# A change to a kernel

A Trainium2 kernel in raw Bass for eight cores. Each change is traced through the code before it is run; then its result is given, and at the end why.

## The inputs

From the reference program:

~~~python
kernel_name = 'mk_hybrid_d1_jaxref_1024_02ed6e'
~~~

The reference program's inputs, by name, type and shape, before any split over the cores:

~~~text
L0_attn_a_x: float32 [16, 2048, 1024]
L0_attn_a_Wq: float32 [1024, 1024]
L0_attn_a_bq: float32 [1024]
L0_attn_a_Wk: float32 [1024, 1024]
L0_attn_a_bk: float32 [1024]
L0_attn_a_Wv: float32 [1024, 1024]
L0_attn_a_bv: float32 [1024]
L0_attn_a_Wo: float32 [1024, 1024]
L0_attn_b_Wq: float32 [1024, 1024]
L0_attn_b_Wk: float32 [1024, 1024]
L0_attn_b_Wv: float32 [1024, 1024]
L0_attn_b_Wo: float32 [1024, 1024]
L0_attn_b_bo: float32 [1024]
L0_ffn_Wp1: float32 [1024, 128]
L0_ffn_bp1: float32 [128]
L0_ffn_Wp2: float32 [128, 8]
L0_ffn_bp2: float32 [8]
L0_ffn_W1: float32 [8, 1024, 2048]
L0_ffn_b1: float32 [8, 2048]
L0_ffn_W2: float32 [8, 2048, 1024]
L0_ffn_b2: float32 [8, 1024]
L0_ffn_Wo: float32 [1024, 1024]
L0_ffn_bo: float32 [1024]
~~~

## The kernel

This version passes the check below. Parts that the changes do not touch are left out, as marked.

~~~python
import numpy as np
from contextlib import ExitStack
import concourse.bass as bass
import concourse.mybir as mybir
from concourse.bass_utils import run_bass_kernel_spmd
from concourse.bass_core_rust import IndirectOffsetOnAxis
F32 = mybir.dt.float32
BF16 = mybir.dt.bfloat16
I32 = mybir.dt.int32
ALU = mybir.AluOpType
AX = mybir.AxisListType
AF = mybir.ActivationFunctionType
B, S, D = 16, 2048, 1024
H, HD = 16, 64
NSEQ = 2
NT = S // 128
NG = S // 512
NCH = D // 128
FF = 2048
NFC = FF // 128
NEXP, NAV = 8, 128
INV_SCALE_A = 1.0 / 32.0
SCALE_B = float(64 ** -0.25)
EPS_LN = 1e-5
EPS_B = 1e-6
TWO_PI_HI = float(np.float32(2 * np.pi))
TWO_PI_LO = float(2 * np.pi - np.float64(np.float32(2 * np.pi)))
KB = 1024
SEMS = (
    "const",
    "frq",
    "tab",
    "sin",
    "ld0", "ld1", "ld2", "ld3", "ld4", "ld5", "ld6", "ld7",
    "sd0", "sd1", "sd2", "sd3",
    "lns",
    "lnr",
    "lna",
    "lnv",
    "ldp",
    "bos",
    "tr",
    "tra",
    "trd",
    "wk0", "wk1", "wv0", "wv1", "wq0", "wq1", "wo0", "wo1", "bk", "bq", "bv", "bo",
    "kmm",
    "kev",
    "pmm",
    "pt1",
    "shf",
    "rope",
    "ones",
    "wks", "wr0", "wr1",
    "vmm",
    "vev",
    "qmm",
    "qev",
    "st",
    "ex",
    "pvh",
    "pv",
    "nev",
    "nrm",
    "om",
    "res",
    "xl",
    "rl0", "rl1", "rl2", "rl3", "bo3",
    "rpe",
    "rac",
    "rdv",
    "rpl",
    "g10", "g11", "g12", "g13", "g14", "g15", "g16", "g17",
    "g20", "g21", "g22", "g23", "g24", "g25", "g26", "g27",
    "gb1", "gb2",
    "hm",
    "hev",
    "rm",
    "rev",
    "prep",
    "padd",
    "bq_",
    "bk_",
    "bv_",
    "qsm",
    "qex",
    "qn",
    "qt",
    "qte",
    "kst",
    "kex",
    "vcp",
    "ks",
    "ksd",
    "ctx",
    "cne",
    "att",
    "aev",
    "az",
)
class Table:
    def __init__(self):
        self.at = {}
        self.n = {}
        self.known = False
    def again(self):
        self.n = {}
        self.known = True
    def N(self, sem, key=None, by=1):
        self.n[sem] = self.n.get(sem, 0) + by
        if key is not None:
            self.at[sem, key] = self.n[sem]
        return by
    def V(self, sem, key):
        return self.at[sem, key] if self.known else self.at.get((sem, key), 1)
    def last(self, sem):
        return self.n[sem]
def emit(nc, T):
    N, V, last = T.N, T.V, T.last
    es = ExitStack()
    xin = nc.dram_tensor("xin", [NSEQ, S, D], F32, kind="ExternalInput")
    yout = nc.dram_tensor("yout", [NSEQ, S, D], F32, kind="ExternalOutput")
    xs = nc.dram_tensor("xs", [NSEQ, S, D], F32, kind="Internal")
    wks = nc.dram_tensor("wks", [128, NCH, D], BF16, kind="Internal")
# ... lines 124 to 133 left out
    ]:
        dr[name] = nc.dram_tensor(name, shape, F32, kind="ExternalInput")
    sm = {name: es.enter_context(nc.semaphore(name)) for name in SEMS}
    place = [16512]
    def sb(name, shape, dt=F32):
        n = 4 if dt in (F32, I32) else 2
        for k in shape[1:]:
            n *= k
        t = nc.alloc_sbuf_tensor_at(name, shape, dt, offset=place[0])
        place[0] += (n + 31) // 32 * 32
        assert place[0] <= nc.sbuf_usable_end, name
        return t
# ... lines 146 to 162 left out
    def put(off, name, shape, dt=F32):
        place[0] = area + int(off * KB)
        return sb(name, shape, dt)
    w_v = put(0, "a_wv", [128, NCH, D], BF16)
    w_q = put(16, "a_wq", [128, NCH, D], BF16)
    w_o = put(32, "a_wo", [128, NCH, D], BF16)
# ... lines 169 to 215 left out
    F_ = {1: layer(1, (0, 64), (136, 48), 32, 96, (152, 112), 120, 128, 132, 160, 192),
# ... lines 217 to 236 left out
    R_ = {(1, 0): router_place("a", 180, 184), (1, 1): router_place("f1", 200, 196),
# ... lines 238 to 262 left out
    def extra(j):
        return (j - 9) // 2 if j in (9, 11, 13, 15) else None
    def b_slot(k):
        return (k + 4) % 6
    wide = [es.enter_context(nc.psum_tensor(f"wide{i}", [128, 2, 512], F32)) for i in range(2)]
    bank = [es.enter_context(nc.psum_tensor(f"bank{i}", [128, 512], F32)) for i in range(4, 8)]
    half = [wide[0][:, 0, :], wide[0][:, 1, :], wide[1][:, 0, :], wide[1][:, 1, :]] + [b[:] for b in bank]
    def flip(i):
        return half[i].bitcast(BF16).rearrange("p (c t) -> p c t", c=NCH)
    def dsrc(n, s):
        return {"a": xin, "f": xs, "b": xs}[PH[n]][s]
    def ddst(n, s):
        return yout[s] if n == len(PH) - 1 else xs[s]
    def rows(ap, t):
        return ap[t * 128:(t + 1) * 128, :]
    PH = ("a", "f", "b", "f")
    def flip_at(s, ci):
        if ci < 24 and ci % (2 + s) == 2 * s:
            return 8 * s + (4 + ci // 2, (ci - 2) // 3)[s]
        return None
    def stats_at(s, ci):
        t0 = 4 if s == 0 else 8
        tt = flip_at(s, ci)
        return ([t0, t0 + 1] if ci == 0 else []) + ([tt + 2] if tt is not None and tt + 2 < NT else [])
    def ln_buf(s, t):
        return t % 4 if s == 0 else 1 if t < 8 else 1 + t % 2
    def o_buf(s, t):
        return 0 if t < 12 else ((0, 2, 3, 0), (0, 1, 2, 3))[s][t - 12]
    def ln_sem(s, t):
        return "lnv" if s == 1 and t < 8 else "lna"
    def pool_init(g):
# ... lines 294 to 296 left out
        g.memset(sels[:], 0.0).then_inc(sm["const"], N("const"))
        g.wait_ge(sm["const"], last("const"))
        g.affine_select(out=ident[:], in_=ident[:], compare_op=ALU.not_equal,
                        fill=1.0, base=0, pattern=[[-1, 128]], channel_multiplier=1)
# ... lines 301 to 321 left out
        ins = g.iota(grid[:], pattern=[[128, NFC]], base=0, channel_multiplier=1,
               allow_small_or_imprecise_dtypes=True)
        ins.then_inc(sm["const"], N("const"))
        for b in range(NG):
            g.wait_ge(sm["const"], last("const"))
            g.memset(poff[32 * b:32 * b + 32, :], float(512 * b)).then_inc(sm["const"], N("const"))
        g.wait_ge(sm["const"], last("const"))
        f3 = frow[:].rearrange("p (b i) -> p b i", b=NG)
        for i in range(32):
            ins = g.memset(f3[:, :, i], float(np.float32(10000.0 ** (-i / 32.0))))
        ins.then_inc(sm["const"], N("const", "all"))
    def place(key):
        return 8 + key[1] if key[0] == 3 and key[1] < 4 else key[-1] % 8
    def pool_rstd(g, key):
        i = place(key)
        g.wait_ge(sm["lns"], V("lns", key))
        g.tensor_scalar(rn[:, i, 0:1], mv[:, i, 1:2], EPS_LN, None, ALU.add).then_inc(sm["lnr"], N("lnr"))
        g.wait_ge(sm["lnr"], last("lnr"))
        g.tensor_tensor(rn[:, i, 0:1], rn[:, i, 0:1], mhalf[:, 0:1], ALU.pow).then_inc(sm["lnr"], N("lnr"))
        g.wait_ge(sm["lnr"], last("lnr"))
        g.tensor_scalar(rn[:, i, 1:2], mv[:, i, 0:1], rn[:, i, 0:1], -1.0, ALU.mult, ALU.mult
                        ).then_inc(sm["lnr"], N("lnr", key))
    def load_w(g, n, nm, dst, src):
        for hf in range(2):
            g.dma_start(dst[:, hf * 4:hf * 4 + 4, :],
                        src.rearrange("(c p) j -> p c j", p=128)[:, hf * 4:hf * 4 + 4, :]
                        ).then_inc(sm[f"{nm}{hf}"], N(f"{nm}{hf}", n, 16))
    def pool_attn_a(g, n):
        load_w(g, n, "wk", w_k, dr["aWkT"])
        load_w(g, n, "wq", w_q, dr["aWqT"])
        load_w(g, n, "wv", w_v, dr["aWvT"])
        load_w(g, n, "wo", w_o, dr["aWoT"])
        for s in range(NSEQ):
            if s > 0:
                g.wait_ge(sm["nrm"], V("nrm", (s - 1, NG * NCH - 1)))
            g.dma_start(bv_bc[:], dr["abv"][0:1, :].partition_broadcast(128)).then_inc(sm["bv"], N("bv", (n, s), 16))
            if s == 0:
                for tt in range(4):
                    pool_rstd(g, (n, s, tt))
            for g_ in range(NG):
                if s == 1 and g_ == 1:
                    pool_router_ones(g, 1, 0)
                for c in range(NCH):
                    for tt in stats_at(s, g_ * 8 + c):
                        pool_rstd(g, (n, s, tt))
                    pool_cos(g, "kev", (s, "k", g_, c), c, g_)
                if s == 1 and g_ == 1:
                    pool_router(g, 1, 0)
            for c in range(NCH):
                pool_cos(g, "kev", (s, "q", 0, c), c, 0)
            g.wait_ge(sm["pmm"], V("pmm", (s, "k", NG - 1, NCH - 1)))
            if s == 0:
                g.wait_ge(sm["wks"], V("wks", n))
            g.memset(v_sb[:, 0:6, :, 64:128], 1.0).then_inc(sm["ones"], N("ones", s))
            if s == 1:
                g.wait_ge(sm["rdv"], V("rdv", (1, 0, "idx")))
                g.wait_ge(sm["vmm"], V("vmm", (s, NG * 8 - 1)))
                gather_w1(g, 1, 0, range(0, 4))
            for g_ in range(1, NG):
                for c in range(NCH):
                    pool_cos(g, "qev", (s, "q", g_, c), c, g_)
            if s == 0:
                for t in range(8):
                    pool_rstd(g, (n, 1, t))
            else:
                g.wait_ge(sm["qmm"], V("qmm", (s, "q", NG - 1, NCH - 1)))
                for k in range(4):
                    pool_rstd(g, (1, k))
                    gather_w1(g, 1, 0, range(4 + k, 5 + k))
                gather_w2(g, 1, 0, range(0, 8))
    def pool_cos(g, sem, key, c, g_):
        g.wait_ge(sm[sem], V(sem, key))
        prev = before_chunk(key, 2)
        if prev:
            g.wait_ge(sm["rope"], V("rope", prev))
        g.tensor_tensor(rt1[:, c % 2, :], raw[:, c % 2, :], cos_t[:, g_ * 512:(g_ + 1) * 512], ALU.mult
                        ).then_inc(sm["pt1"], N("pt1", key))
    CHUNKS = [(s, k, g_, c) for s in range(NSEQ) for k, g_ in
              [("k", 0), ("k", 1), ("k", 2), ("k", 3), ("q", 0), ("q", 1), ("q", 2), ("q", 3)]
              for c in range(NCH)]
    def before_chunk(key, by):
        i = CHUNKS.index(key) - by
        return CHUNKS[i] if i >= 0 else None
    def gather_w1(g, n, s, cs):
        for c in cs:
            g.indirect_dma_start(F_[n].w1[s][:, c, :], None, dr["fW1"][:],
                                 IndirectOffsetOnAxis(idxw1[:, s, c:c + 1], 0)
                                 ).then_inc(sm[f"g1{c}"], N(f"g1{c}", (n, s), 16))
            if c == NCH - 1:
                g.indirect_dma_start(b1f[:, s, :], None, dr["fb1r"][:], IndirectOffsetOnAxis(idxb[:, s:s + 1], 0)
                                     ).then_inc(sm["gb1"], N("gb1", (n, s), 16))
    def gather_w2(g, n, s, cs):
        for c in cs:
            if c >= 8:
                g.wait_ge(sm[f"g2{c % 8}"], V(f"g2{c % 8}", (n, s, c - 8)))
            g.indirect_dma_start(F_[n].w2[s][c // 8][:, c % 8, :], None, dr["fW2"][:],
                                 IndirectOffsetOnAxis(idxw2[:, s, c:c + 1], 0)
                                 ).then_inc(sm[f"g2{c % 8}"], N(f"g2{c % 8}", (n, s, c), 16))
            if c == NFC - 1:
                g.indirect_dma_start(b2f[:, s, :], None, dr["fb2r"][:], IndirectOffsetOnAxis(idxb[:, s:s + 1], 0)
                                     ).then_inc(sm["gb2"], N("gb2", (n, s), 16))
    def pool_router_ones(g, n, s):
        g.wait_ge(sm["rl3"], V("rl3", (n, s)))
        g.memset(R_[n, s].ones[:], 1.0).then_inc(sm["rpl"], N("rpl", (n, s, "ones")))
    def pool_router(g, n, s):
        r = R_[n, s]
        g.wait_ge(sm["rdv"], V("rdv", (n, s, "var")))
        g.tensor_tensor(r.var[:], r.var[:], mhalf[:, 0:1], ALU.pow).then_inc(sm["rpl"], N("rpl", (n, s, "rstd")))
# ... lines 430 to 511 left out
    def pool_program(g):
        pool_init(g)
        pool_attn_a(g, 0)
        pool_ffn(g, 1)
        pool_attn_b(g, 2)
        pool_ffn(g, 3)
    stores = [0]
    def load_x(sy, n, key, sem, dst, s, t):
        sy.dma_start(dst, rows(dsrc(n, s), t)).then_inc(sm[sem], N(sem, key, 16))
    def store_x(sy, n, key, src, s, t):
        i = stores[0] % 4
        if stores[0] >= 4:
            sy.wait_ge(sm[f"sd{i}"], last(f"sd{i}"))
        T.at["slot", key] = i
        sy.dma_start(rows(ddst(n, s), t), src).then_inc(sm[f"sd{i}"], N(f"sd{i}", key, 16))
        stores[0] += 1
    def stored(sy, key):
        i = T.at.get(("slot", key), 0)
        sy.wait_ge(sm[f"sd{i}"], V(f"sd{i}", key))
    def all_stored(sy):
        for i in range(4):
            sy.wait_ge(sm[f"sd{i}"], last(f"sd{i}"))
    def load_kv(sy, s, t):
        b = ln_buf(s, t)
        load_x(sy, 0, (0, s, t), f"ld{b}", x_buf[b], s, t)
    def load_o(sy, s, t):
        b = o_buf(s, t)
        load_x(sy, 0, (0, "o", s, t), f"ld{b}", x_buf[b], s, t)
    def store_o(sy, s, t):
        sy.wait_ge(sm["res"], V("res", (0, s, t, 1)))
        store_x(sy, 0, (0, s, t), x_buf[o_buf(s, t)], s, t)
    def load_router(sy, n, s):
        r = R_[n, s]
        sy.dma_start(r.xl[:], xs[s, S - 1:S, :].rearrange("o (c p) -> p (o c)", p=128),
                     allow_slow_non_contiguous=True).then_inc(sm["xl"], N("xl", (n, s), 16))
        sy.dma_start(r.wp1[:], dr["fWp1"].rearrange("(c p) f -> p c f", p=128)
                     ).then_inc(sm["rl0"], N("rl0", (n, s), 16))
        sy.dma_start(r.bp1[:], dr["fbp1"][:]).then_inc(sm["rl1"], N("rl1", (n, s), 16))
        sy.dma_start(r.wp2[:], dr["fWp2"][:]).then_inc(sm["rl2"], N("rl2", (n, s), 16))
        sy.dma_start(r.bp2[:], dr["fbp2"][0:1, :].partition_broadcast(128)
                     ).then_inc(sm["rl3"], N("rl3", (n, s), 16))
    def sp_attn_a(sy, n):
# ... lines 554 to 563 left out
        for s in range(NSEQ):
# ... lines 565 to 582 left out
            if s == 0:
# ... lines 584 to 602 left out
                all_stored(sy)
                sy.wait_ge(sm["nrm"], V("nrm", (s, NG * NCH - 1)))
                load_router(sy, 1, 0)
                for t in range(10, NT):
# ... lines 607 to 621 left out
    def f_ld(k):
        return f"ld{(k + 4) % 8}"
    def sp_ffn(sy, n):
        f = F_[n]
        all_stored(sy)
        if n == 1:
            sy.wait_ge(sm["nrm"], V("nrm", (1, NG * NCH - 1)))
        else:
            sy.wait_ge(sm["lna"], V("lna", (2, NSEQ * NT - 1)))
# ... lines 631 to 650 left out
    def load_b(sy, n, j):
        load_x(sy, n, (n, j), f"ld{b_slot(j)}", b_xt[:, b_slot(j), :], j // NT, j % NT)
# ... lines 653 to 669 left out
    def sp_program(sy):
        sp_attn_a(sy, 0)
        sp_ffn(sy, 1)
        sp_attn_b(sy, 2)
        sp_ffn(sy, 3)
        all_stored(sy)
    def pe_flip(t, src, bk, sem, key):
        for c in range(NCH):
            ins = t.transpose(flip(bk)[:, c, :], src[:, c * 128:(c + 1) * 128], ident[:])
        ins.then_inc(sm[sem], N(sem, key))
    def slot_x(s, g_):
        return ring5[(3 * s + g_) % 5]
    def slot_q(s, g_):
        return ring5[(3 * s + 4 + g_) % 5]
    def pe_a_flip(t, n, s, tt):
        t.wait_ge(sm["lna"], V("lna", (n, s, tt)))
        if tt > 1 and ln_sem(s, tt - 2) == "lna":
            t.wait_ge(sm["tra"], V("tra", (n, s, tt - 2)))
        elif s > 0:
            t.wait_ge(sm["res"], V("res", (n, 0, NT - 1, tt % 2)))
            t.wait_ge(sm["trd"], V("trd", (n, s, 7)))
        pe_flip(t, a_xn[:], 6 + tt % 2, "tr", (n, s, tt))
    def pe_early_flip(t, sem_key):
        t.wait_ge(sm["lnv"], V("lnv", sem_key))
        pe_flip(t, a_xn[:], 6, "tr", sem_key)
# ... lines 695 to 714 left out
    def pe_chunk(t, n, s, kind, g_, c, w, wname):
        key = (s, kind, g_, c)
        prev = before_chunk(key, 2)
        if prev and prev[1:3] in (("k", 0), ("k", 1), ("k", 2), ("k", 3), ("q", 0)):
            t.wait_ge(sm["kev"], V("kev", prev))
        for cc in range(NCH):
            if c == 0 and cc % 4 == 0:
                t.wait_ge(sm[f"{wname}{cc // 4}"], V(f"{wname}{cc // 4}", n))
            ins = t.matmul(half[c % 2], w[:, cc, c * 128:(c + 1) * 128], slot_x(s, g_)[:, cc, :],
                           start=(cc == 0), stop=(cc == NCH - 1))
        ins.then_inc(sm["kmm"], N("kmm", key))
    def pe_swap(t, s, kind, g_, c):
        key = (s, kind, g_, c)
        t.wait_ge(sm["kev"], V("kev", key))
        prev = before_chunk(key, 2)
        if prev and prev[1:3] in (("k", 0), ("k", 1), ("k", 2), ("k", 3), ("q", 0)):
            t.wait_ge(sm["rope"], V("rope", (prev, "t2")))
        t.matmul(half[2 + c % 2], psw[:], raw[:, c % 2, :], start=True, stop=True
                 ).then_inc(sm["pmm"], N("pmm", key))
    def pe_tables(t):
        t.wait_ge(sm["tab"], V("tab", "cos"))
        t.wait_ge(sm["sin"], V("sin", "sin"))
        for i in range(2 * NG):
            if i > 1:
                t.wait_ge(sm["sin"], V("sin", i - 2))
            t.matmul(half[4 + i % 2], sels[:, i % 2, i // 2, :], tcs[:, i % 2, :], start=True, stop=True
                     ).then_inc(sm["frq"], N("frq", i))
    def pe_out_mm(t, s, qg, u, cc, bk):
        tl, hf = u // 2, u % 2
        return t.matmul(half[bk], slot_q(s, qg)[:, cc, tl * 128:(tl + 1) * 128],
                        w_o[:, cc, hf * 512:(hf + 1) * 512], start=(cc == 0), stop=(cc == NCH - 1))
    def pe_last_out(t, n, s, u):
        if u == 0:
            t.wait_ge(sm["nrm"], V("nrm", (s, NG * NCH - 1)))
        else:
            uu = (NG - 1) * 8 + u - 2
            t.wait_ge(sm["res"], V("res", (n, s, uu // 2, uu % 2)))
        for cc in range(NCH):
            ins = pe_out_mm(t, s, NG - 1, u, cc, 6 + u % 2)
        ins.then_inc(sm["om"], N("om", (n, s, (NG - 1) * 4 + u // 2, u % 2)))
    def pe_v(t, n, s, i, after):
        g_, tl, hf = i // 8, i // 2 % 4, i % 2
        if after is not None:
            t.wait_ge(sm["vev"], V("vev", (s, after)))
        for cc in range(NCH):
            if s == 0 and i < 2 and cc % 4 == 0:
                t.wait_ge(sm[f"wv{cc // 4}"], V(f"wv{cc // 4}", n))
            ins = t.matmul(half[4 + hf], slot_x(s, g_)[:, cc, tl * 128:(tl + 1) * 128],
                           w_v[:, cc, hf * 512:(hf + 1) * 512], start=(cc == 0), stop=(cc == NCH - 1))
        ins.then_inc(sm["vmm"], N("vmm", (s, i)))
    def v_order(s):
        return list(range(NG * 8)) if s == 0 else [12, 13] + [i for i in range(NG * 8) if i not in (12, 13)]
    def pe_attn_a(t, n, s):
        vo = v_order(s)
# ... lines 769 to 780 left out
        for g_ in range(NG):
            if ln_sem(s, g_ * 4 + 3) == "lna":
                t.wait_ge(sm["tra"], V("tra", (n, s, g_ * 4 + 3)))
            for c in range(NCH):
                pe_chunk(t, n, s, "k", g_, c, w_k, "wr" if s else "wk")
                if (g_, c) != (0, 0):
                    pe_swap(t, *before_chunk((s, "k", g_, c), 1))
                tt = flip_at(s, g_ * 8 + c)
                if tt is not None:
                    pe_a_flip(t, n, s, tt)
                if s == 1 and (g_, c) in ((1, 3), (2, 0), (2, 5), (3, 4)):
                    if g_ == 1:
                        t.wait_ge(sm["vev"], V("vev", (s, 12)))
                    pe_router(t, 1, 0, ((1, 3), (2, 0), (2, 5), (3, 4)).index((g_, c)), 4)
        for c in range(NCH):
            pe_chunk(t, n, s, "q", 0, c, w_q, "wq")
            pe_swap(t, *before_chunk((s, "q", 0, c), 1))
        for j, i in enumerate(vo):
            if s == 1 and j < 2:
                continue
            if s == 1 and j == 2:
                t.wait_ge(sm["rdv"], V("rdv", (1, 0, "idx")))
            pe_v(t, n, s, i, vo[j - 2] if j > 1 else None)
            if j == 2 * s:
                pe_swap(t, s, "q", 0, NCH - 1)
        t.wait_ge(sm["rope"], V("rope", (s, "q", 0, NCH - 1)))
        def place_of(i):
            return i // 128, i // 16 % 8, i % 16
        def scores(i):
            qg, hp, kc = place_of(i)
            if kc == 0 and qg > 0:
                t.wait_ge(sm["rope"], V("rope", (s, "q", qg, hp)))
            for hh in range(2):
                r = slice(hh * 64, hh * 64 + 64)
                ins = t.matmul(wide[i % 2][:, hh, :], k_sb[r, hp, kc * 128:(kc + 1) * 128],
                               slot_q(s, qg)[r, hp, :], start=True, stop=True)
            ins.then_inc(sm["st"], N("st", (s, i)))
        rows2 = (slice(0, 64), slice(64, 128))
        def value_halves(i, rg):
            hp, kc = i // 16 % 8, i % 16
            if rg != turn[0]:
                t.wait_ge(sm["pvh"], last("pvh"))
            for hh in range(2):
                if kc == 0 and i > 0 and rg == turn[0]:
                    t.wait_ge(sm["nev"], V("nev", (s, i // 16 - 1, hh)))
                r = rows2[hh ^ rg]
                ins = t.matmul(half[4 + hh], v_sb[r, kc, hp, hh * 64:hh * 64 + 128],
                               e_sb[r, i % 4, hh * 512:(hh + 1) * 512],
                               start=(kc == 0 and rg == turn[0]), stop=(kc == NT - 1 and rg != turn[0]))
            if rg != turn[0]:
                ins.then_inc(sm["pv"], N("pv", (s, i)))
            else:
                ins.then_inc(sm["pvh"], N("pvh"))
        def values_whole(i):
            hp, kc = i // 16 % 8, i % 16
            for hh in range(2):
                ins = t.matmul(half[4 + hh], v_sb[:, kc, hp, hh * 64:hh * 64 + 128],
                               e_sb[:, i % 4, hh * 512:(hh + 1) * 512], start=False, stop=(kc == NT - 1))
            ins.then_inc(sm["pv"], N("pv", (s, i)))
        def early_flip(qg, r):
            if r > 1:
                t.wait_ge(sm["trd"], V("trd", (n, 1, r - 2) if s == 0 else (1, r - 2)))
            else:
                t.wait_ge(sm["qev"], V("qev", (s, "q", NG - 1, NCH - 1)))
            pe_early_flip(t, (n, 1, r - 1) if s == 0 else (1, r - 1))
        def query_burst(qg, r, ccs):
            if ccs[0] == 0 and not (qg == 0 and r == 0):
                t.wait_ge(sm["qev"], V("qev", before_chunk((s, "q", qg + 1, r), 1)))
            for cc in ccs:
                ins = t.matmul(half[6], w_q[:, cc, r * 128:(r + 1) * 128], slot_x(s, qg + 1)[:, cc, :],
                               start=(cc == 0), stop=(cc == NCH - 1))
            if cc == NCH - 1:
                ins.then_inc(sm["qmm"], N("qmm", (s, "q", qg + 1, r)))
        def out_burst(qg, r, ccs):
            if ccs[0] == 0:
                if qg == 1 and r == 0:
                    for hf in range(2):
                        t.wait_ge(sm[f"wo{hf}"], V(f"wo{hf}", n))
                else:
                    u = (qg - 1) * 8 + r - 1
                    t.wait_ge(sm["res"], V("res", (n, s, u // 2, u % 2)))
            for cc in ccs:
                if r == 0:
                    t.wait_ge(sm["nrm"], V("nrm", (s, (qg - 1) * 8 + cc)))
                ins = pe_out_mm(t, s, qg - 1, r, cc, 7)
            if cc == NCH - 1:
                ins.then_inc(sm["om"], N("om", (n, s, (qg - 1) * 4 + r // 2, r % 2)))
        def between(i):
            qg, r, kc = place_of(i)
            if kc == 4 and qg == NG - 1 and r > 0 and (s == 0 or r < 5):
                early_flip(qg, r)
            if kc in (2, 6) and qg + 1 < NG:
                query_burst(qg, r, range(kc - 2, kc + 2))
            if kc in (9, 12) and qg > 0:
                out_burst(qg, r, range(0, 4) if kc == 9 else range(4, 8))
        n_st = NG * NCH * NT
        scores(0)
        scores(1)
        t.wait_ge(sm["vev"], V("vev", (s, NG * 8 - 1)))
        t.wait_ge(sm["ones"], V("ones", s))
        turn = [0]
        for i in range(n_st):
            kc = i % 16
            done = ([] if kc == 0 else [i - 1]) + ([i] if kc == 15 else [])
            if kc < 15:
                for j in done if i + 2 < n_st else ():
                    value_halves(j, turn[0])
            t.wait_ge(sm["ex"], V("ex", (s, i)))
            if kc == 15:
                for j in done if i + 2 < n_st else ():
                    value_halves(j, turn[0])
            if i + 2 < n_st:
                scores(i + 2)
                between(i)
                for j in done:
                    value_halves(j, 1 - turn[0])
                if done:
                    turn[0] = 1 - turn[0]
            else:
                between(i)
                for j in done:
                    values_whole(j)
    def f_flip(t, n, k):
        t.wait_ge(sm["lna"], V("lna", (n, k)))
        if k > 5:
            t.wait_ge(sm["trd"], V("trd", (n, k - 2)))
        pe_flip(t, F_[n].xn[:, k % 2, :], 6 + k % 2, "tr", (n, k))
    def pe_hidden(t, n, G, fc):
        f, s = F_[n], G // NG
        if fc == 0:
            if G == 0 and n == 3:
                t.wait_ge(sm["tra"], V("tra", (3, 3)))
                t.wait_ge(sm["vcp"], V("vcp", (2, NSEQ * NT - 1, 1)))
            else:
                t.wait_ge(sm["trd"], V("trd", (n, G * 4 + 3)))
        if fc > 1 or G > 0:
            t.wait_ge(sm["hev"], V("hev", (n, G, fc - 2) if fc > 1 else (n, G - 1, NFC - 2 + fc)))
        for c in range(NCH):
            if fc == 0 and G % NG == 0:
                t.wait_ge(sm[f"g1{c}"], V(f"g1{c}", (n, s)))
            ins = t.matmul(half[fc % 2], f.w1[s][:, c, fc * 128:(fc + 1) * 128], f.xnT[G % 2][:, c, :],
                           start=(c == 0), stop=(c == NCH - 1))
        ins.then_inc(sm["hm"], N("hm", (n, G, fc)))
    def pe_ffn(t, n, done):
        f = F_[n]
        for G in range(2 * NG):
            s = G // NG
            for fc in range(done if G == 0 else 0, NFC):
                pe_hidden(t, n, G, fc)
                if G == 0 and n == 1 and 4 <= fc < 12:
                    pe_last_out(t, 0, 1, fc - 4)
            for jc in range(NCH):
                if jc > 1 or G > 0:
                    t.wait_ge(sm["rev"], V("rev", (n, G, jc - 2) if jc > 1 else (n, G - 1, NCH - 2 + jc)))
                for fc in range(NFC):
                    if jc == 0:
                        t.wait_ge(sm["hev"], V("hev", (n, G, fc)))
# ... lines 938 to 942 left out
                if G == 1 and jc % 2 == 0:
                    if jc == 0:
                        t.wait_ge(sm["res"], V("res", (n, 3, 0)))
                    pe_router(t, n, 1, jc // 2, 4)
                flips = (3, 4, 6, 7) if G == 0 else (1, 3, 5, 7)
                if jc in flips and G + 1 < 2 * NG:
                    if G == 0 and jc == 3:
                        t.wait_ge(sm["res"], V("res", (0, 1, NT - 1, 1) if n == 1 else (2, NSEQ * NT - 1, 1)))
                    f_flip(t, n, (G + 1) * 4 + flips.index(jc))
            if G == 2 * NG - 1 and n == 1:
                t.wait_ge(sm["trd"], V("trd", (n, 8 * NG - 2)))
                b_flip(t, 2, 0)
            for u in range(8):
                tl, hf = u // 2, u % 2
                k = G * 4 + tl
                if G > 0 or u > 1:
                    t.wait_ge(sm["res"], V("res", (n, k - 1, hf)))
                if G == 1 and u == 0:
                    t.wait_ge(sm["rdv"], V("rdv", (n, 1, "lg")))
                for jc in range(NCH):
                    if u == 0:
                        t.wait_ge(sm["rev"], V("rev", (n, G, jc)))
                        if G == 0 and jc % 4 == 0:
                            t.wait_ge(sm[f"wo{jc // 4}"], V(f"wo{jc // 4}", n))
                    ins = t.matmul(half[4 + hf], f.rs[:, jc, tl * 128:(tl + 1) * 128],
                                   f.wo[:, jc, hf * 512:(hf + 1) * 512], start=(jc == 0), stop=(jc == NCH - 1))
                ins.then_inc(sm["om"], N("om", (n, k, hf)))
    def b_flip(t, n, j):
        t.wait_ge(sm["lna"], V("lna", (n, j)))
        if j > 1:
            t.wait_ge(sm["qte"], V("qte", (n, j - 2)))
        pe_flip(t, b_xn[:, j % 2, :], 6 if j == 0 else 5, "tr", (n, j))
    def pe_attn_b(t, n):
        nj = NSEQ * NT
        C = [wide[1][:, 0, :].rearrange("p (c e) -> p c e", c=4), wide[1][:, 1, :].rearrange("p (c e) -> p c e", c=4)]
        att8 = half[4].rearrange("p (c t) -> p c t", c=NCH)
        ks8 = half[4][:, 0:16].rearrange("p (c b) -> p c b", c=NCH)
        def proj(j, w, wname, b0, sem):
            for hf in range(2):
                for cc in range(NCH):
                    if j == 0 and cc % 4 == 0:
                        t.wait_ge(sm[f"{wname}{cc // 4}"], V(f"{wname}{cc // 4}", n))
                    ins = t.matmul(half[b0 + hf], b_xnT[:, j % 2, cc, :], w[:, cc, hf * 512:(hf + 1) * 512],
                                   start=(cc == 0), stop=(cc == NCH - 1))
                ins.then_inc(sm[sem], N(sem, (n, j, hf)))
# ... lines 988 to 1084 left out
    def pe_program(t):
        t.wait_ge(sm["const"], V("const", "all"))
        t.matmul(half[0][:, 0:1], frow[:], one1[0:1, :], start=True, stop=True).then_inc(sm["frq"], N("frq", "col"))
        for s in range(NSEQ):
            pe_attn_a(t, 0, s)
        pe_ffn(t, 1, 0)
        pe_attn_b(t, 2)
        pe_ffn(t, 3, 6)
    def dve_tables(v):
        def step(ins, key=None):
            ins.then_inc(sm["tab"], N("tab", key))
            v.wait_ge(sm["tab"], last("tab"))
        v.wait_ge(sm["frq"], V("frq", "col"))
        step(v.tensor_copy(fcol[:], half[0][:, 0:1]))
# ... lines 1099 to 1113 left out
    def dve_stats(v, key, x, ld, ldkey):
        i = place(key)
        v.wait_ge(sm[ld], V(ld, ldkey))
        for h2 in range(2):
            ins = v.bn_stats(st6[:, i % 8, h2, :], x[:, h2 * 512:(h2 + 1) * 512])
        ins.then_inc(sm["lns"], N("lns"))
        v.wait_ge(sm["lns"], last("lns"))
        v.bn_aggr(mv[:, i, :], st6[:, i % 8, :, :]).then_inc(sm["lns"], N("lns", key))
    def dve_early(v, key, prev, ld, ldkey):
        dve_stats(v, key, x_buf[1], ld, ldkey)
        if prev:
            v.wait_ge(sm["tr"], V("tr", prev))
        v.wait_ge(sm["lnr"], V("lnr", key))
        i = place(key)
        v.tensor_scalar(a_xn[:], x_buf[1], rn[:, i, 0:1], rn[:, i, 1:2], ALU.mult, ALU.add
                        ).then_inc(sm["lnv"], N("lnv", key))
    def dve_early_out(v, key, dst):
        v.wait_ge(sm["tr"], V("tr", key))
        v.tensor_copy(dst, flip(6)).then_inc(sm["trd"], N("trd", key))
    def dve_kv_stats(v, s, t):
        b = ln_buf(s, t)
        dve_stats(v, (0, s, t), x_buf[b], f"ld{b}", (0, s, t))
    def dve_rotate(v, key, psem, bk, dst):
        s, kind, g_, c = key
        v.wait_ge(sm[psem], V(psem, key))
        v.tensor_tensor(rt2[:, c % 2, :], half[bk], sin_t[:, g_ * 512:(g_ + 1) * 512], ALU.mult
                        ).then_inc(sm["rope"], N("rope", (key, "t2")))
        v.wait_ge(sm["rope"], last("rope"))
        v.wait_ge(sm["pt1"], V("pt1", key))
        v.tensor_tensor(dst, rt1[:, c % 2, :], rt2[:, c % 2, :], ALU.add).then_inc(sm["rope"], N("rope", key))
    PAIRS = [i ^ 1 for i in range(32)]
    def dve_rotate_own(v, key, dst):
        s, kind, g_, c = key
        v.wait_ge(sm["qev"], V("qev", key))
        v.stream_shuffle(rt2[:, c % 2, :], raw[:, c % 2, :], PAIRS).then_inc(sm["shf"], N("shf", key))
        v.wait_ge(sm["shf"], last("shf"))
        v.tensor_tensor(rt2[:, c % 2, :], rt2[:, c % 2, :], sin_t[:, g_ * 512:(g_ + 1) * 512], ALU.mult
                        ).then_inc(sm["rope"], N("rope", (key, "t2")))
        v.wait_ge(sm["rope"], last("rope"))
        v.wait_ge(sm["pt1"], V("pt1", key))
        v.tensor_tensor(dst, rt1[:, c % 2, :], rt2[:, c % 2, :], ALU.add).then_inc(sm["rope"], N("rope", key))
    def dve_last_out(v, s, u):
        dve_residual(v, s, (NG - 1) * 8 + u, 6 + u % 2)
    def dve_residual(v, s, u, bk):
        tt, hf = u // 2, u % 2
        b = o_buf(s, tt)
        if hf == 0:
            v.wait_ge(sm[f"ld{b}"], V(f"ld{b}", (0, "o", s, tt)))
        v.wait_ge(sm["om"], V("om", (0, s, tt, hf)))
        x = x_buf[b][:, hf * 512:(hf + 1) * 512]
        v.tensor_tensor(x, x, half[bk], ALU.add).then_inc(sm["res"], N("res", (0, s, tt, hf)))
    def dve_v(v, n, s, i):
        tt, hf = i // 2, i % 2
        v.wait_ge(sm["vmm"], V("vmm", (s, i)))
        v.tensor_tensor(v_sb[:, tt, hf * 4:hf * 4 + 4, :].rearrange("p c (b d) -> p c b d", b=3)[:, :, 0:3:2, :],
                        half[4 + hf].rearrange("p (c b d) -> p c b d", c=4, b=2),
                        bv_bc[:, hf * 512:(hf + 1) * 512].rearrange("p (c b d) -> p c b d", c=4, b=2),
                        ALU.add).then_inc(sm["vev"], N("vev", (s, i)))
    def dve_attn_a(v, n, s):
# ... lines 1173 to 1184 left out
        for g_ in range(NG):
# ... lines 1186 to 1201 left out
        def evict(i):
            v.wait_ge(sm["pv"], V("pv", (s, i * 16 + 15)))
            if i > 0:
                v.wait_ge(sm["nrm"], V("nrm", (s, i - 1)))
            for hh in range(2):
                v.tensor_copy(pv_x[:, hh, :], half[4 + hh]).then_inc(sm["nev"], N("nev", (s, i, hh)))
        def normalize(i):
            dst = slot_q(s, i // 8)[:, i % 8, :]
            v.wait_ge(sm["nev"], last("nev"))
            v.tensor_copy(pv_s[0:64, :], pv_x[64:128, 0, :])
            v.tensor_copy(pv_s[64:128, :], pv_x[0:64, 1, :]).then_inc(sm["nrm"], N("nrm"))
            v.wait_ge(sm["nrm"], last("nrm"))
            v.reciprocal(pv_s[:], pv_s[:]).then_inc(sm["nrm"], N("nrm"))
            v.wait_ge(sm["nrm"], last("nrm"))
            for hh in range(2):
                r = slice(hh * 64, hh * 64 + 64)
                ins = v.tensor_tensor(dst[r, :], pv_x[r, hh, :], pv_s[r, :], ALU.mult)
            ins.then_inc(sm["nrm"], N("nrm", (s, i)))
        def query(i):
            key = (s, "q", i // 8 + 1, i % 8)
            v.wait_ge(sm["qmm"], V("qmm", key))
            if i == 0 and s == 0:
                v.wait_ge(sm["bq"], V("bq", n))
            prev = before_chunk(key, 2)
            v.wait_ge(sm["pt1"], V("pt1", prev))
            v.tensor_scalar(raw[:, i % 2, :], half[6], bq_c[:, i % 8:i % 8 + 1], None, ALU.add
                            ).then_inc(sm["qev"], N("qev", key))
# ... lines 1229 to 1249 left out
    def dve_router(v, n, s, part, bk):
        r = R_[n, s]
        def step(ins, key=None):
            ins.then_inc(sm["rdv"], N("rdv", key and (n, s, key)))
            v.wait_ge(sm["rdv"], last("rdv"))
        if part != 2:
            v.wait_ge(sm["rpe"], V("rpe", (n, s, part)))
# ... lines 1257 to 1283 left out
    def dve_ffn(v, n):
        f = F_[n]
        def flip_out(k):
            v.wait_ge(sm["tr"], V("tr", (n, k)))
            v.tensor_copy(f.xnT[k // 4 % 2][:, :, k % 4 * 128:(k % 4 + 1) * 128], flip(6 + k % 2)
                          ).then_inc(sm["trd"], N("trd", (n, k)))
# ... lines 1290 to 1294 left out
        for G in range(2 * NG):
            for tl in range(4):
# ... lines 1297 to 1304 left out
                i = place((n, k))
                v.tensor_scalar_add(f.r1[:, tl:tl + 1], rn[:, i, 0:1], 1.0).then_inc(sm["prep"], N("prep"))
                v.wait_ge(sm["prep"], last("prep"))
                x = f.xt[:, k % 8, :]
                v.tensor_scalar(x, x, f.r1[:, tl:tl + 1], rn[:, i, 1:2], ALU.mult, ALU.add
# ... lines 1310 to 1325 left out
    def dve_attn_b(v, n):
# ... lines 1327 to 1331 left out
        def residual(j):
            v.wait_ge(sm["padd"], V("padd", (n, j)))
            for hf in range(2):
                x = b_xt[:, b_slot(j), hf * 512:(hf + 1) * 512]
                v.wait_ge(sm["om"], V("om", (n, j, hf)))
                v.tensor_tensor(x, x, half[6 + hf], ALU.add).then_inc(sm["res"], N("res", (n, j, hf)))
        stored(v, (1, nj - 8))
        stored(v, (1, nj - 6))
        for j in range(nj + 2):
# ... lines 1341 to 1343 left out
            if 0 <= p < nj:
                if p % NT == 0:
                    v.memset(kk[:, 0, :], EPS_B / SCALE_B).then_inc(sm["ksd"], N("ksd"))
                v.wait_ge(sm["ksd"], last("ksd"))
                v.wait_ge(sm["ks"], V("ks", (n, p)))
                v.tensor_tensor(kk[:, 1, :], kk[:, 0, :], ks8[:, :, 0], ALU.add).then_inc(sm["ksd"], N("ksd"))
                v.wait_ge(sm["ksd"], last("ksd"))
                v.reciprocal(rk[:], kk[:]).then_inc(sm["ksd"], N("ksd"))
                v.wait_ge(sm["ksd"], last("ksd"))
                v.tensor_tensor(kk[:, 0, :], kk[:, 0, :], ks8[:, :, 1], ALU.add
                                ).then_inc(sm["ksd"], N("ksd", (n, p, "rd")))
# ... lines 1355 to 1359 left out
            if j < nj:
                v.wait_ge(sm["bq_"], V("bq_", (n, j, 1)))
                v.reduce_max(mx16[:], qv, axis=AX.X).then_inc(sm["qsm"], N("qsm"))
                v.wait_ge(sm["qsm"], last("qsm"))
                v.tensor_tensor(q3, qv, mx16[:, :, None].broadcast_to([128, H, HD]), ALU.subtract
                                ).then_inc(sm["qsm"], N("qsm", (n, j, "sub")))
# ... lines 1366 to 1374 left out
                v.reduce_sum(sm16[:], eq[:, j % 2, :].rearrange("p (h d) -> p h d", h=H), axis=AX.X
                             ).then_inc(sm["qsm"], N("qsm"))
                v.wait_ge(sm["qsm"], last("qsm"))
                v.reciprocal(sm16[:], sm16[:]).then_inc(sm["qsm"], N("qsm", (n, j, "rec")))
                v.wait_ge(sm["kex"], V("kex", (n, j)))
# ... lines 1380 to 1392 left out
    def dve_program(v):
        for s in range(NSEQ):
            dve_attn_a(v, 0, s)
        dve_ffn(v, 1)
        dve_attn_b(v, 2)
        dve_ffn(v, 3)
    def act_tables(a):
        a.wait_ge(sm["tab"], V("tab", "ang"))
        a.activation(tsh[:], ang[:], AF.Sin, scale=0.5).then_inc(sm["sin"], N("sin", "half"))
        a.activation(tcs[:, 1, :], ang[:], AF.Sin).then_inc(sm["sin"], N("sin", "sin"))
        for i in range(2 * NG):
            b, dst = i // 2, (cos_t, sin_t)[i % 2]
            a.wait_ge(sm["frq"], V("frq", i))
            a.copy(dst[:, b * 512:(b + 1) * 512], half[4 + i % 2]).then_inc(sm["sin"], N("sin", i))
    def act_ln(a, key, x, dst):
        i = place(key)
        a.wait_ge(sm["lnr"], V("lnr", key))
        a.activation(dst, x, AF.Identity, bias=rn[:, i, 1:2], scale=rn[:, i, 0:1]
                     ).then_inc(sm["lna"], N("lna", key))
    def act_router(a, n, s, bk):
        r = R_[n, s]
        a.wait_ge(sm["rpe"], V("rpe", (n, s, 2)))
        a.wait_ge(sm["rl1"], V("rl1", (n, s)))
        a.activation(r.gate[:], half[bk][:, 16:17], AF.Gelu, bias=r.bp1[:]).then_inc(sm["rac"], N("rac", (n, s)))
    def act_attn_a(a, n, s):
        def tile(tt):
            if tt > 0:
                a.wait_ge(sm["tr"], V("tr", (n, s, tt - 1)))
            act_ln(a, (n, s, tt), x_buf[ln_buf(s, tt)], a_xn[:])
        def flip_out(tt):
            a.wait_ge(sm["tr"], V("tr", (n, s, tt)))
            a.copy(slot_x(s, tt // 4)[:, :, tt % 4 * 128:(tt % 4 + 1) * 128], flip(6 + tt % 2)
                   ).then_inc(sm["tra"], N("tra", (n, s, tt)))
        def chunk(kind, g_, c, bias):
            key = (s, kind, g_, c)
            a.wait_ge(sm["kmm"], V("kmm", key))
            prev = before_chunk(key, 2)
            if prev:
                psem = "pmm" if prev[1] == "k" or prev[2] == 0 else "shf"
                a.wait_ge(sm[psem], V(psem, prev))
                a.wait_ge(sm["pt1"], V("pt1", prev))
            a.activation(raw[:, c % 2, :], half[c % 2], AF.Identity, bias=bias[:, c:c + 1]
                         ).then_inc(sm["kev"], N("kev", key))
        if s == 0:
            for tt in range(4):
# ... lines 1438 to 1443 left out
        for g_ in range(NG):
# ... lines 1445 to 1455 left out
        for i in range(NG * NCH * NT):
# ... lines 1457 to 1459 left out
            a.activation(e_sb[:, i % 4, :], wide[i % 2][:].rearrange("p a b -> p (a b)"), AF.Exp, scale=INV_SCALE_A
                         ).then_inc(sm["ex"], N("ex", (s, i)))
    def act_hidden(a, n, G, fc):
        s = G // NG
        a.wait_ge(sm["hm"], V("hm", (n, G, fc)))
        a.activation(F_[n].h[:, fc, :], half[fc % 2], AF.Gelu, bias=b1f[:, s, fc:fc + 1]
                     ).then_inc(sm["hev"], N("hev", (n, G, fc)))
    def act_ffn(a, n, done):
        f = F_[n]
        def tile(k):
            if k > 5:
                a.wait_ge(sm["tr"], V("tr", (n, k - 2)))
            act_ln(a, (n, k), f.xt[:, k % 8, :], f.xn[:, k % 2, :])
# ... lines 1473 to 1503 left out
    def act_b_ln(a, n, j):
        if j > 1:
            a.wait_ge(sm["tr"], V("tr", (n, j - 2)))
        act_ln(a, (n, j), b_xt[:, b_slot(j), :], b_xn[:, j % 2, :])
# ... lines 1508 to 1510 left out
        def flip_out(j):
            a.wait_ge(sm["tr"], V("tr", (n, j)))
            if j > 1:
                a.wait_ge(sm["bv_"], V("bv_", (n, j - 2, 1)))
            a.copy(b_xnT[:, j % 2, :, :], flip(6 if j == 0 else 5)).then_inc(sm["tra"], N("tra", (n, j)))
# ... lines 1516 to 1528 left out
        def attention_out(j, b):
            if j % NT * 2 + b == 0:
                return
            a.wait_ge(sm["att"], V("att", (n, j, b)))
            if j > 1:
                a.wait_ge(sm["om"], V("om", (n, j - 2, 1)))
            a.copy(af[:, j % 2, :, b * 64:(b + 1) * 64], att8).then_inc(sm["aev"], N("aev", (n, j, b)))
# ... lines 1536 to 1590 left out
    def act_program(a):
        for s in range(NSEQ):
            act_attn_a(a, 0, s)
        act_ffn(a, 1, 0)
        act_attn_b(a, 2)
        act_ffn(a, 3, 6)
    with nc.Block() as block:
        @block.tensor
        def _(e):
            pe_program(e)
        @block.vector
        def _(e):
            dve_program(e)
        @block.scalar
        def _(e):
            act_program(e)
        @block.gpsimd
        def _(e):
            pool_program(e)
        @block.sync
        def _(e):
            sp_program(e)
    es.close()
    return nc
def build_program():
    table = Table()
    emit(bass.Bass("TRN2", target_bir_lowering=False), table)
    table.again()
    return emit(bass.Bass("TRN2", target_bir_lowering=False), table)
def make_inputs(core, nseq, **w):
    def T(a):
        return np.ascontiguousarray(a.T)
# ... lines 1623 to 1641 left out
def kernel(**inputs):
    inputs = {k: np.asarray(v, dtype=np.float32) for k, v in inputs.items()}
    ncores = 8
    nc = build_program()
    in_maps = [make_inputs(core, NSEQ, **inputs) for core in range(ncores)]
    res = run_bass_kernel_spmd(nc, in_maps, core_ids=list(range(ncores)))
    out = np.empty((B, S, D), dtype=np.float32)
    for core in range(ncores):
        out[core * NSEQ:(core + 1) * NSEQ] = np.asarray(res.results[core]["yout"]).reshape(NSEQ, S, D)
    return out
~~~

## The check

Each version is built for the chip and then run in the instruction-level simulator with its race detector on. The run must end, and the outputs must be finite and agree with the reference within bounds. A version can fail by a data race, a semaphore race, a deadlock, NaN or inf, wrong values, a read of memory that it has not written, or a refusal by the build. The simulator fills memory that was never written with NaN and refuses most reads of bytes that still belong to an earlier tile.

## Change 1, to the kernel above

~~~diff
--- before.py
+++ after.py
@@ -57,7 +57,6 @@
     "qev",
     "st",
     "ex",
-    "pvh",
     "pv",
     "nev",
     "nrm",
@@ -362,9 +361,12 @@
                 if s == 1 and g_ == 1:
                     pool_router_ones(g, 1, 0)
                 for c in range(NCH):
-                    for tt in stats_at(s, g_ * 8 + c):
+                    tiles = stats_at(s, g_ * 8 + c)
+                    if (g_, c) == (0, 0):
+                        pool_rstd(g, (n, s, tiles.pop(0)))
+                    pool_cos(g, "kev", (s, "k", g_, c), c, g_)
+                    for tt in tiles:
                         pool_rstd(g, (n, s, tt))
-                    pool_cos(g, "kev", (s, "k", g_, c), c, g_)
                 if s == 1 and g_ == 1:
                     pool_router(g, 1, 0)
             for c in range(NCH):
@@ -818,8 +820,6 @@
         rows2 = (slice(0, 64), slice(64, 128))
         def value_halves(i, rg):
             hp, kc = i // 16 % 8, i % 16
-            if rg != turn[0]:
-                t.wait_ge(sm["pvh"], last("pvh"))
             for hh in range(2):
                 if kc == 0 and i > 0 and rg == turn[0]:
                     t.wait_ge(sm["nev"], V("nev", (s, i // 16 - 1, hh)))
@@ -829,8 +829,6 @@
                                start=(kc == 0 and rg == turn[0]), stop=(kc == NT - 1 and rg != turn[0]))
             if rg != turn[0]:
                 ins.then_inc(sm["pv"], N("pv", (s, i)))
-            else:
-                ins.then_inc(sm["pvh"], N("pvh"))
         def values_whole(i):
             hp, kc = i // 16 % 8, i % 16
             for hh in range(2):
@@ -843,36 +841,42 @@
             else:
                 t.wait_ge(sm["qev"], V("qev", (s, "q", NG - 1, NCH - 1)))
             pe_early_flip(t, (n, 1, r - 1) if s == 0 else (1, r - 1))
-        def query_burst(qg, r, ccs):
-            if ccs[0] == 0 and not (qg == 0 and r == 0):
+        def query_half(qg, r, k):
+            cc, rg = k % 8, k // 8
+            if k == 0 and not (qg == 0 and r == 0):
                 t.wait_ge(sm["qev"], V("qev", before_chunk((s, "q", qg + 1, r), 1)))
-            for cc in ccs:
-                ins = t.matmul(half[6], w_q[:, cc, r * 128:(r + 1) * 128], slot_x(s, qg + 1)[:, cc, :],
-                               start=(cc == 0), stop=(cc == NCH - 1))
-            if cc == NCH - 1:
+            ins = t.matmul(half[6], w_q[rows2[rg], cc, r * 128:(r + 1) * 128], slot_x(s, qg + 1)[rows2[rg], cc, :],
+                           start=(k == 0), stop=(k == 15))
+            if k == 15:
                 ins.then_inc(sm["qmm"], N("qmm", (s, "q", qg + 1, r)))
-        def out_burst(qg, r, ccs):
-            if ccs[0] == 0:
+        def out_half(qg, r, k):
+            cc, rg = (k % 7, 1 - k // 7) if k < 14 else (7, k - 14)
+            if r == 0 and (k < 7 or k == 14):
+                t.wait_ge(sm["nrm"], V("nrm", (s, (qg - 1) * 8 + cc)))
+            if k == 0:
                 if qg == 1 and r == 0:
                     for hf in range(2):
                         t.wait_ge(sm[f"wo{hf}"], V(f"wo{hf}", n))
                 else:
                     u = (qg - 1) * 8 + r - 1
                     t.wait_ge(sm["res"], V("res", (n, s, u // 2, u % 2)))
-            for cc in ccs:
-                if r == 0:
-                    t.wait_ge(sm["nrm"], V("nrm", (s, (qg - 1) * 8 + cc)))
-                ins = pe_out_mm(t, s, qg - 1, r, cc, 7)
-            if cc == NCH - 1:
+            tl, hf = r // 2, r % 2
+            ins = t.matmul(half[7], slot_q(s, qg - 1)[rows2[rg], cc, tl * 128:(tl + 1) * 128],
+                           w_o[rows2[rg], cc, hf * 512:(hf + 1) * 512], start=(k == 0), stop=(k == 15))
+            if k == 15:
                 ins.then_inc(sm["om"], N("om", (n, s, (qg - 1) * 4 + r // 2, r % 2)))
+        steps = ((0, 1), (2, 3), (4,), (5,), (6,), (7,), (8,), (9,), (10,), (11,), (12,), (13,), (14,), (15,), (), ())
+        steps_late = ((), (0, 1, 2, 3)) + steps[2:]
         def between(i):
             qg, r, kc = place_of(i)
-            if kc == 4 and qg == NG - 1 and r > 0 and (s == 0 or r < 5):
+            flips = qg == NG - 1 and r > 0 and (s == 0 or r < 5)
+            if kc == 0 and flips:
                 early_flip(qg, r)
-            if kc in (2, 6) and qg + 1 < NG:
-                query_burst(qg, r, range(kc - 2, kc + 2))
-            if kc in (9, 12) and qg > 0:
-                out_burst(qg, r, range(0, 4) if kc == 9 else range(4, 8))
+            for k in (steps_late if flips else steps)[kc]:
+                if qg + 1 < NG:
+                    query_half(qg, r, k)
+                if qg > 0:
+                    out_half(qg, r, k)
         n_st = NG * NCH * NT
         scores(0)
         scores(1)
@@ -881,24 +885,24 @@
         turn = [0]
         for i in range(n_st):
             kc = i % 16
-            done = ([] if kc == 0 else [i - 1]) + ([i] if kc == 15 else [])
-            if kc < 15:
-                for j in done if i + 2 < n_st else ():
+            ahead = [i - 1] if kc > 2 else []
+            behind = [i - 2, i - 1] if kc == 2 else [i] if kc == 15 else []
+            if i + 2 < n_st:
+                for j in ahead:
                     value_halves(j, turn[0])
-            t.wait_ge(sm["ex"], V("ex", (s, i)))
-            if kc == 15:
-                for j in done if i + 2 < n_st else ():
+                t.wait_ge(sm["ex"], V("ex", (s, i)))
+                scores(i + 2)
+                for j in behind:
                     value_halves(j, turn[0])
-            if i + 2 < n_st:
-                scores(i + 2)
                 between(i)
-                for j in done:
+                for j in ahead + behind:
                     value_halves(j, 1 - turn[0])
-                if done:
+                if ahead + behind:
                     turn[0] = 1 - turn[0]
             else:
+                t.wait_ge(sm["ex"], V("ex", (s, i)))
                 between(i)
-                for j in done:
+                for j in ahead + behind:
                     values_whole(j)
     def f_flip(t, n, k):
         t.wait_ge(sm["lna"], V("lna", (n, k)))
~~~

### Trace

1. The diff in order.
 - `SEMS`: "pvh" is dropped.
 - `pool_attn_a`: at (g_, c) = (0, 0) one `pool_rstd`, then `pool_cos`, then the other tiles; elsewhere `pool_cos` comes first.
 - `value_halves`: the wait on "pvh" and its increment go (banks 4 and 5).
 - `query_burst` becomes `query_half`: sixteen 64-row matmuls into bank 6.
 - `out_burst` becomes `out_half`: sixteen 64-row matmuls into bank 7, with the "nrm" waits rearranged.
 - `steps`, `steps_late`, `between`: new spreading over kc; flips move from kc 4 to kc 0.
 - Main loop: `ahead` and `behind` replace `done`; the values of kc 0 and 1 are taken at kc 2.

2. Is "pvh" still used by name? The increment, the wait and the `SEMS` entry go together, and no other printed line names it. This closes.

3. Pool order. For s = 0, ci = 0, `flip_at` gives 4, so `stats_at` returns [4, 5, 6]. Before: rstd 4, 5, 6, then cos. Now: rstd 4, cos, rstd 5, 6. Could ACT need rstd 5 before it produces "kev" for chunk 0? ACT's `tile(5)` waits on "tr" of tile 4, which PE issues after chunk 0. Whether ACT runs `tile(5)` before `chunk` 0 is in left-out lines of `act_attn_a`. For s = 1 the list is [8, 9], and 8 stays in front. At ci = 2, rstd 7 follows cos 2, while the flip of tile 7 comes at ci = 6, so there is slack. No printed line shows a cycle.

4. Ring `e_sb[:, i % 4, :]`. kc 0 and 1 are consumed at kc 2, after `scores` of kc 4. The exp of kc 4 reuses slot 0 and needs "pv" of kc 0. At kc 2 PE waits only on "ex" of kc 2, then issues both halves of kc 0, so "pv" comes without "ex" of kc 3 or 4. At kc 15 `ahead` = [14] and `behind` = [15], with "ex" of 15 waited before its reads. `scores(i + 2)` follows "ex" i, which frees `wide[i % 2]`. Closed as far as the printed lines go; ACT's own wait is left out.

5. Accumulation flags. For kc 0, `start` is true only in the first half, when `rg == turn[0]`. At kc 2 the order is first(0), first(1), second(0), second(1): one clear per bank, then adds. The "nev" wait stands before that start. At the end of a sequence, i = n_st-2 and n_st-1 use `values_whole` with start False. The sums are complete.

6. New operands. `w_q[rows2[rg], cc, ...]` and `slot_x(...)[rows2[rg], cc, :]` start at partition 0 or 64 on both sides and are 64 rows deep. For `out_half`, k 0–6 gives cc 0–6 at rows 64–127, k 7–13 gives cc 0–6 at rows 0–63, k 14 and 15 give cc 7 in both halves. All sixteen pieces occur once. For r = 0, every cc is waited on "nrm" at its first use (k < 7, and k = 14). The writer is `normalize`, and it precedes the read.

7. Do the later "qmm" and "om" (k = 15, at kc 13) create a cycle? At kc 12 PE waits on "nrm" of head 7 of the previous group. If DVE ran `query` before that `normalize`, it would block on "qmm", which is issued at kc 13. DVE's loop order is left out. The flip at kc 0 waits on "lnv" r-1, and that order is also left out. Undecided, with no printed fault.

8. What did "pvh" order? In `value_halves`, `r = rows2[hh ^ rg]`. With rg = 0, bank 4 takes rows 0–63 and bank 5 rows 64–127; with rg = 1 they are exchanged. So the second half writes each bank from the other row tile. The removed lines `t.wait_ge(sm["pvh"], last("pvh"))` stood exactly at that switch. The Trainium skill's page on PSUM says that different row tiles may not access one bank at the same time, that software must provide the synchronization, and that two such TensorE writes into one bank × quadrant raise the collision error. The outputs span all 128 partitions, so every quadrant is shared.

9. Does something else order the switch? The flip of `turn[0]` keeps rg equal from the second halves of one trip to the first halves of the next, so that boundary is not a switch. Inside a trip it is. "ex" i is waited after the `ahead` halves, but it depends on `scores(i)`, issued two trips before; it shows nothing about those halves. "nrm", "res", "qev" and "wo" concern other matmuls.
 - Middle trip, kc 5: values in banks 4 and 5, scores on both row groups, query and out pieces, then the exchanged halves. The scores give distance in time, not a completion wait.
 - kc 2, qg = 0: 14 flips per block return `turn[0]` to 0. First(1) puts bank 4 on rows 0–63 and bank 5 on rows 64–127; one query piece on rows 0–63 follows; then second(0) writes bank 4 from rows 64–127, which need not queue behind the query piece.
 - kc 15: 13 flips make `turn[0]` 1. `steps[15]` is `()`, so first(15) in bank 4 from rows 64–127, then bank 5 from rows 0–63, is followed at once by second(14) into bank 4 from rows 0–63. No matmul or wait lies between the two pairs.

10. Does PE order itself close it? The skill's tensor-engine page says matmuls start and end in program order, yet those on different row groups run concurrently, with starts about 4 ns apart. Monotone ends do not say that one has ended before the next starts. At kc 15 only the row group's occupancy by the bank-5 matmul separates them, and no semaphore does.

11. The same question for banks 6 and 7. `query_half` switches row tile between k = 7 (kc 5) and k = 8 (kc 6). `out_half` switches at k 6 to 7, and at k 14 to 15. Each pair is one trip apart with an "ex" wait in between, but that "ex" belongs to older scores, so no wait covers the earlier piece's completion either.

12. Weighing. Flags, ring, operands and coverage hold; two ordering questions rest on left-out lines. What remains is row-tile writes to banks 4 and 5 whose completion wait has gone, closest at kc 15 and kc 2, on every schedule. The forecast is a PSUM bank conflict reported as a data race. The doubt is that pipeline occupancy may keep the writes apart in the simulator's model.

Verdict before the run: it fails with a data race (chance of passing: 36 in 100).

### Result

The version failed with a data race.

~~~text
PsumBankConflict: PSUM bank conflict (core 0): PE WRITE(bank4) and the earlier PE WRITE(bank4) both use PSUM bank 4, partitions 0-31, and nothing orders them: the earlier instruction is PE instruction #770 and engine PE is only synchronized with PE instructions through #759. PSUM collision: two Tensor Engine matmuls from different row tiles (stationary operands at SBUF partitions 0 and 64, tiling mode 64x128) write the same PSUM bank quadrant (partitions 0-127 and 0-127) without ordering. The PE array runs different row tiles of one tiling mode concurrently; on trn2 this is NRT error 1004 (PSUM_COLLISION) at 4 or more fp32 columns per matmul and silently wrong sums at 1-2 columns.
Prior Instruction I-1195 :  PE Matmult out=[dt.float32@bank4_set:[[512, 128], [1, 512]]] in=[dt.bfloat16@e_sb_72_set+1024:[[4096, 64], [1, 512]], dt.bfloat16@v_sb_64_set+1536:[[24576, 64], [1, 128]]] start_tensor_calc=False stop_tensor_calc=False tile_size=(64, 128) tile_position=(0, 0) 
Current Instruction I-1198 :  PE Matmult out=[dt.float32@bank4_set:[[512, 128], [1, 512]]] in=[dt.bfloat16@e_sb_72_set+262144:[[4096, 64], [1, 512]], dt.bfloat16@v_sb_64_set+1572864:[[24576, 64], [1, 128]]] start_tensor_calc=False stop_tensor_calc=False tile_size=(64, 128) tile_position=(64, 0) 
~~~

## Trying a fix

Steps 8 to 11 found it. I-1195 (rows 0-63) and I-1198 (rows 64-127) write bank4, #770 against #759. The deleted "pvh" wait ordered that switch. A repair needs it back, plus waits before query k 8 and out k 7 and 15.

~~~diff
--- before.py
+++ after.py
@@ -58,4 +58,5 @@
     "st",
     "ex",
+    "pvh",
     "pv",
     "nev",
@@ -821,4 +822,6 @@
         def value_halves(i, rg):
             hp, kc = i // 16 % 8, i % 16
+            if rg != turn[0]:
+                t.wait_ge(sm["pvh"], last("pvh"))
             for hh in range(2):
                 if kc == 0 and i > 0 and rg == turn[0]:
@@ -830,4 +833,6 @@
             if rg != turn[0]:
                 ins.then_inc(sm["pv"], N("pv", (s, i)))
+            else:
+                ins.then_inc(sm["pvh"], N("pvh"))
         def values_whole(i):
             hp, kc = i // 16 % 8, i % 16
@@ -846,4 +851,6 @@
             if k == 0 and not (qg == 0 and r == 0):
                 t.wait_ge(sm["qev"], V("qev", before_chunk((s, "q", qg + 1, r), 1)))
+            if k == 8:
+                t.wait_ge(sm["pvh"], last("pvh"))
             ins = t.matmul(half[6], w_q[rows2[rg], cc, r * 128:(r + 1) * 128], slot_x(s, qg + 1)[rows2[rg], cc, :],
                            start=(k == 0), stop=(k == 15))
@@ -862,4 +869,6 @@
                     t.wait_ge(sm["res"], V("res", (n, s, u // 2, u % 2)))
             tl, hf = r // 2, r % 2
+            if k in (7, 15):
+                t.wait_ge(sm["pvh"], last("pvh"))
             ins = t.matmul(half[7], slot_q(s, qg - 1)[rows2[rg], cc, tl * 128:(tl + 1) * 128],
                            w_o[rows2[rg], cc, hf * 512:(hf + 1) * 512], start=(k == 0), stop=(k == 15))
~~~

Every row-tile switch in banks 4 to 7 now follows a wait on a first-half increment issued after the earlier write; for query and out pieces it is the increment of the same trip. PE completes in order, so the count covers them. PE waits only on its own issued work, so the new waits add no cycle. The remaining risk is the left-out DVE order around "qmm" at kc 13 and "nrm" at kc 12, which could deadlock. Chance of passing: 83 in 100.

The patched version passed the check.

The pass confirms that the simulator accepts this order; the patched version was not run on a chip. The patch cures the fault but takes back the removal of "pvh". Its query and out waits also cover that trip's first value halves, more than those pieces need. No run tested them alone. "issued after the earlier write" is false for bank 5: there the increment sits on the earlier write itself. "it is the increment of the same trip" is also too wide: in bank 6 the step from k = 15 of one query chunk (rows 64-127) to k = 0 of the next (rows 0-63) follows the "pvh" waits of kc 14 and 15, and the "qev" wait orders it too.

## Why change 1 failed

The deciding rule is in the Trainium skill's PSUM page: different row tiles of one tiling mode may not write one bank × quadrant unordered. Before the change, the "pvh" increment and wait protected the swap that `r = rows2[hh ^ rg]` makes. By that page a chip does not arbitrate: such writes, here 512 columns wide, raise error 1004. How far these two overlap in time is not run.

The trace in hindsight. The forecast was right. Steps 8 and 9 decided it; the reported pair is step 9's kc 2 case, and its 14 flips, 13 flips and row tiles recount correctly.

Step 4 has a false statement: "At kc 2 PE waits only on "ex" of kc 2". For i > 0 `value_halves` also waits on "nev" of the previous head, and `out_half` at k = 4 waits on "nrm" when r = 0 and qg > 0.

Steps 3, 4 and 7 rested partly on left-out lines. The patched version keeps those hunks and passes, so their cycle doubts close in the simulator. Step 12's doubt about pipeline occupancy is settled too: the checker asks for ordering.

Step 11's second fault, in banks 6 and 7, was never reported by a run. The patched version orders those switches, but no run shows whether the checker would have refused them.

To carry over. When a matmul accumulation is split into 64-row halves that write one PSUM bank, check that a completion wait or an explicit drain stands at each change of row tile; waits that depend on earlier matmuls do not cover it.
